# A change to a kernel

A Trainium2 kernel in raw Bass. Each change is traced through the code before it is run; then its result is given, and at the end why.

## The inputs

The reference program's inputs, by name, type and shape:

~~~text
x: float32 [6250, 128]
src: int32 [206250]
dst: int32 [206250]
edge_attr_128: float32 [206250, 128]
L0_gnn_W_w: float32 [128, 128]
L0_gnn_W_b: float32 [128]
L0_gnn_a_w: float32 [256, 1]
L0_gnn_a_b: float32 [1]
L1_gnn_ln_gamma: float32 [128]
L1_gnn_ln_beta: float32 [128]
L1_gnn_phi_w1: float32 [128, 128]
L1_gnn_phi_b1: float32 [128]
L1_gnn_phi_w2: float32 [128, 128]
L1_gnn_phi_b2: float32 [128]
L1_gnn_theta_w: float32 [128, 128]
L1_gnn_theta_b: float32 [128]
L2_gnn_Wl: float32 [128, 128]
L2_gnn_bl: float32 [128]
L2_gnn_Wr: float32 [128, 128]
L2_gnn_br: float32 [128]
L3_gnn_W: float32 [128, 128]
L3_gnn_att_src: float32 [1, 4, 32]
L3_gnn_att_dst: float32 [1, 4, 32]
L3_gnn_bias: float32 [128]
~~~

## The kernel

This version passes the check below. Parts that the changes do not touch are left out, as marked.

~~~python
import concourse.bass as bass
from concourse import mybir
from contextlib import ExitStack
F32 = mybir.dt.float32
I32 = mybir.dt.int32
BF16 = mybir.dt.bfloat16
ALU = mybir.AluOpType
ACT = mybir.ActivationFunctionType
AX = mybir.AxisListType
ENG = mybir.EngineType
P = 128
N, E, D = 6250, 206250, 128
HEADS, HEAD_DIM = 4, 32
NB = -(-N // P)
# ... lines 15 to 17 left out
HALF = 16
PAIRS = HALF // 2
ET = 1616
E_LAST = E - (P - 1) * ET
NPAIR = -(-((E + NB * (2 * P - 1)) // (2 * P)) // (2 * PAIRS)) * 2 * PAIRS
NT = 2 * NPAIR
NH = NT // HALF
NTX = NT + 4 * HALF
SLOTS = NT * P
PAYC = NTX
W = 132
# ... lines 29 to 34 left out
BLOCK_RANGE = "block numbers are clamped to 0..NB-1 where they are made"
# ... lines 36 to 39 left out
class PhaseSemaphores:
    def __init__(self, nc):
        self.nc, self.taken = nc, []
    def __call__(self):
        self.taken.append(self.nc.alloc_semaphore(fresh("sem")))
# ... lines 45 to 49 left out
    def __init__(self, eng, sem, start=0):
        self.eng, self.sem, self.n, self.start = eng, sem, 0, start
    def link(self, ins):
        self.n += 1
        ins.then_inc(self.sem, 1)
        self.eng.wait_ge(self.sem, self.start + self.n)
# ... lines 56 to 59 left out
def gnn_kernel(nc, ins, out):
    es = ExitStack()
    sb = lambda shape, dt=F32: es.enter_context(nc.sbuf_tensor(fresh("buf"), shape, dt))
# ... lines 63 to 68 left out
    with es:
# ... lines 70 to 73 left out
        idx = sb([P, NTX], I32)
# ... lines 75 to 79 left out
        agg = sb([P, NB, W])
# ... lines 81 to 83 left out
        with nc.sbuf_tensor([P, NB, 1], F32) as a_src:
# ... lines 85 to 95 left out
        with nc.sbuf_tensor([P, NB, 2 * HEADS], F32) as seg:
# ... lines 97 to 100 left out
def sort_phase(nc, ins, x_sb, iota, ident, ones, pay_a, pay_b, blk_a, blk_b, listed):
    es = ExitStack()
    sb = lambda shape, dt=F32: es.enter_context(nc.sbuf_tensor(fresh("buf"), shape, dt))
    sem = PhaseSemaphores(nc)
    es.callback(sem.give_back)
    G = HALF // 2
    with es:
        src, dst, eno = sb([P, ET], I32), sb([P, ET], I32), sb([P, ET], I32)
        after = sb([P, ET], I32)
# ... lines 110 to 122 left out
        ps = es.enter_context(nc.psum_tensor(fresh("psum"), [P, 3, 512], F32))
        loaded, made, filled, dve_chain, pool_chain, counted, prefixed, ranked = (sem() for _ in range(8))
        staged, slot_free, out0, out1 = (sem() for _ in range(4))
        rank_a, rank_b, scattering, consts = sem(), sem(), sem(), sem()
        recorded, in_dram, ran, counted_falls, fell, run_known = (sem() for _ in range(6))
        assert PAYC % 4 == 0 and ET % (2 * G) == 0
        with nc.Block() as block:
            @block.sync
            def _(sp):
# ... lines 132 to 151 left out
                with sp.If(1 - scattered):
                    with sp.Fori(0, NPAIR // PAIRS) as i:
                        starts = nc.values_load_multi_w_load_instructions(
                            qfrom[0:1, bass.ds(i * PAIRS, PAIRS)], engines=[ENG.SP], min_val=0, max_val=E,
                            skip_runtime_bounds_check_because="the starts are clamped to 0..E where they are made")[1]
# ... lines 157 to 192 left out
            def _(act):
                n = ET // (2 * G)
                def stage(k):
# ... lines 196 to 319 left out
def load_order(nc, pay, idx, eid, loc):
    with (nc.sbuf_tensor([P, NTX, 4], I32) as rec, nc.semaphore() as loaded, nc.semaphore() as spread, nc.Block() as block):
# ... lines 322 to 335 left out
def load_order_by_dst(nc, pay, ones, blk, idx, loc, first):
    es = ExitStack()
    sb = lambda shape, dt=F32: es.enter_context(nc.sbuf_tensor(fresh("buf"), shape, dt))
    sem = lambda: es.enter_context(nc.semaphore(fresh("sem")))
    HP = NPAIR // 2
    assert HP <= 512
    with es:
        rec, blkf, pair_blk, place, valid, node = sb([P, NTX, 4], I32), sb([1, NPAIR]), sb([P, NPAIR]), sb([P, NT]), sb([P, NT]), sb([P, NT])
        ps = es.enter_context(nc.psum_tensor(fresh("psum"), [P, 2, 512], F32))
        loaded, floated, spread, dve_chain = (sem() for _ in range(4))
        with nc.Block() as block:
# ... lines 347 to 350 left out
            def _(pe):
                pe.wait_ge(floated, 1)
                for k in range(2):
                    last = nc.tensor.matmul(ps[:, k, 0:HP], ones[0:1, :], blkf[:, k * HP:(k + 1) * HP], start=True, stop=True)
# ... lines 355 to 402 left out
    return dict(stage=sb([P, KB, j, P]), hT=sb([P, j, P]), psT=es.enter_context(nc.psum_tensor(fresh("psum"), [P, j, 512], F32)),
                psO=es.enter_context(nc.psum_tensor(fresh("psum"), [P, 512], F32)), staged=sem(), transposed=sem(), turned=sem(),
                produced=sem(), consumed=sem(), j=j)
# ... lines 406 to 416 left out
                t = nc.tensor.transpose(m["psT"][:, j, 0:P], m["stage"][:, k, j, :], ident[:])
# ... lines 418 to 431 left out
def l0_nodes(nc, c, ins, a_src):
    es = ExitStack()
    sb = lambda shape, dt=F32: es.enter_context(nc.sbuf_tensor(fresh("buf"), shape, dt))
    sem = lambda: es.enter_context(nc.semaphore(fresh("sem")))
    tab = c["tab"]
    with es:
        tmp, st, m = sb([P, NB, D]), ln_buffers(sb, sem), mm_buffers(es, nc, sb, sem, 1)
        w, wb, aw = sb([D, D]), sb([P, D]), sb([P, 2, D])
        loaded, stats, dve_chain, tabled, stored, scored = (sem() for _ in range(6))
# ... lines 441 to 479 left out
def onehot(nc, c, oh, tile0):
    return nc.vector.tensor_tensor(oh, bc(c["iota"][:].unsqueeze(1), [P, HALF, P]),
                                   bc(c["loc"][:, bass.ds(tile0, HALF)].unsqueeze(2), [P, HALF, P]), ALU.is_equal)
# ... lines 483 to 485 left out
def pair_blocks(nc, engine, blk, i, h, ahead=0):
    return nc.values_load_multi_w_load_instructions(
        blk[0:1, bass.ds(i * (2 * PAIRS) + (h + ahead) * PAIRS, PAIRS)], engines=[engine], min_val=0, max_val=NB - 1,
        skip_runtime_bounds_check_because=BLOCK_RANGE)[1]
def sum_pairs(nc, ps, oh, rows, width):
    for q in range(PAIRS):
        for s in range(2):
            last = nc.tensor.matmul(ps[:, q // 3, (q % 3) * W:(q % 3) * W + width], oh[:, 2 * q + s, :], rows[:, 2 * q + s, 0:width],
# ... lines 494 to 500 left out
def turn_onehot(nc, c, oh, psT, sg):
    for t in range(4):
        last = nc.tensor.transpose(psT[:, sg % 2, t * P:(t + 1) * P], oh[:, 4 * sg + t, :], c["ident"][:])
    return last
def l0_edges(nc, c, ins, blk, a_src):
    es = ExitStack()
    sb = lambda shape, dt=F32: es.enter_context(nc.sbuf_tensor(fresh("buf"), shape, dt))
    sem = PhaseSemaphores(nc)
    es.callback(sem.give_back)
    agg = c["agg"]
    with es:
        stage, rows, oh = sb([P, 2, HALF], I32), sb([P, 2, HALF, W]), sb([P, 2, HALF, P])
# ... lines 513 to 515 left out
        psT = es.enter_context(nc.psum_tensor(fresh("psum"), [P, 2, 512], F32))
        psE = es.enter_context(nc.psum_tensor(fresh("psum"), [P, 512], F32))
        psM = es.enter_context(nc.psum_tensor(fresh("psum"), [P, 2, 512], F32))
        psA = es.enter_context(nc.psum_tensor(fresh("psum"), [P, 3, 512], F32))
        (loaded, staged, got0, got1, gathering, hot, ohT_ps, ohT_ready, expanded, maxed, max_turned, max_run, max_spread, newmax,
         weights, weighted, summed, scaled, added, dve_chain) = (sem() for _ in range(20))
        got = (got0, got1)
        DV = 6
        with nc.Block() as block:
# ... lines 525 to 539 left out
            def _(act):
# ... lines 541 to 546 left out
                def weigh(n, h):
                    act.wait_ge(newmax, n + 1)
                    nc.scalar.activation(p[:, h, :], e2[:], ACT.Exp, bias=negm[:])
                    nc.scalar.activation(fac[:, h:h + 1], mold[:], ACT.Exp, bias=negm[:]).then_inc(weights, 1)
# ... lines 551 to 564 left out
            def _(pe):
                def spread(n, h, blocks):
                    pe.wait_ge(hot, n + 1)
                    for sg in range(4):
                        if sg >= 2:
                            pe.wait_ge(ohT_ready, 4 * n + (sg - 1))
                        turn_onehot(nc, c, hot16[:, h], psT, sg).then_inc(ohT_ps, 1)
                        if sg >= 1:
                            expand(n, sg - 1, blocks)
                    expand(n, 3, blocks)
# ... lines 575 to 579 left out
                def expand(n, sg, blocks):
                    pe.wait_ge(ohT_ready, 4 * n + (sg + 1))
                    for t in range(4):
                        last = nc.tensor.matmul(psE[:, 4 * sg + t:4 * sg + t + 1], ohT[:, sg % 2, t * P:(t + 1) * P],
                                                flat(a_src[:, bass.ds(blocks[(4 * sg + t) // 2], 1), :]), start=True, stop=True)
                    last.then_inc(expanded, 1)
                b0 = nc.values_load_multi_w_load_instructions(blk[0:1, 0:PAIRS], engines=[ENG.PE], min_val=0, max_val=NB - 1,
                                                              skip_runtime_bounds_check_because=BLOCK_RANGE)[1]
                spread(0, 0, b0)
                maximum(0)
                with pe.Fori(0, NH // 2) as i:
                    for h in range(2):
                        blocks = pair_blocks(nc, ENG.PE, blk, i, h, 1)
# ... lines 593 to 599 left out
            def _(dve):
# ... lines 601 to 610 left out
                def weigh(n, h):
                    lp = Chain(dve, dve_chain, start=n * DV + 5)
                    dve.wait_ge(max_turned, n + 1)
                    lp.link(nc.vector.tensor_reduce(m1[:], psM[0:1, 0, 0:P], AX.X, ALU.max))
                    nc.vector.tensor_tensor(mrun[:], mrun[:], m1[:], ALU.max).then_inc(max_run, 1)
                    dve.wait_ge(max_spread, n + 1)
                    lp.link(nc.vector.tensor_scalar(mold[:], negm[:], -1.0, None, ALU.mult))
                    nc.vector.tensor_scalar(negm[:], psM[:, 1, 0:1], -1.0, None, ALU.mult).then_inc(newmax, 1)
                    dve.wait_ge(weights, n + 1)
                    nc.vector.tensor_tensor(oh[:, h], hot16[:, h], bc(p[:, h, :].unsqueeze(2), [P, HALF, P]), ALU.mult).then_inc(weighted, 1)
                    assert lp.n == DV - 4
# ... lines 622 to 630 left out
                with dve.Fori(0, NH // 2) as i:
                    for h in range(2):
                        scores(2 * i + (h + 1), 1 - h, 256 * i + 256 + 256 * h)
                        onehot(nc, c, hot16[:, h], half_of(i, h, 2)).then_inc(hot, 1)
                        blocks = pair_blocks(nc, ENG.DVE, blk, i, h)
# ... lines 636 to 639 left out
def l0_finish(nc, c):
    agg, x = c["agg"], c["x"]
    es = ExitStack()
    sb = lambda shape, dt=F32: es.enter_context(nc.sbuf_tensor(fresh("buf"), shape, dt))
    sem = lambda: es.enter_context(nc.semaphore(fresh("sem")))
    with es:
        z, zi = sb([P, 1]), sb([P, 1])
        ps = es.enter_context(nc.psum_tensor(fresh("psum"), [P, 512], F32))
        dve_chain, zed, total = sem(), sem(), sem()
# ... lines 649 to 660 left out
def store_phase(nc, x_sb, out):
    with nc.semaphore() as stored, nc.Block() as block:
# ... lines 663 to 671 left out
def l1_nodes(nc, c, ins, table1):
    es = ExitStack()
    sb = lambda shape, dt=F32: es.enter_context(nc.sbuf_tensor(fresh("buf"), shape, dt))
    sem = lambda: es.enter_context(nc.semaphore(fresh("sem")))
# ... lines 676 to 703 left out
def l1_edges(nc, c, ins, blk, table1):
    es = ExitStack()
    sb = lambda shape, dt=F32: es.enter_context(nc.sbuf_tensor(fresh("buf"), shape, dt))
    sem = PhaseSemaphores(nc)
    es.callback(sem.give_back)
    agg, tab, edges = c["agg"], c["tab"], ins["edge_attr_128"]
    G = 4 * P
    with es:
        stage, xn, ea, oh = sb([P, 2, 2, HALF], I32), sb([P, 2, HALF, D]), sb([P, 2, HALF, D]), sb([P, 2, HALF, P])
# ... lines 713 to 715 left out
        psX = es.enter_context(nc.psum_tensor(fresh("psum"), [P, 2, 512], F32))
        psS = es.enter_context(nc.psum_tensor(fresh("psum"), [P, 2, 512], F32))
        psA = es.enter_context(nc.psum_tensor(fresh("psum"), [P, 2, 512], F32))
        (loaded, staged, got0, got1, gathering, hot, ohT_ps, ohT_ready, expanded, partial, s_ready, s_act, sT_ps, sT_ready, h_ps,
         h_ready, theta_ps, biased, msg_ready, summed, added) = (sem() for _ in range(21))
        got = (got0, got1)
        with nc.Block() as block:
# ... lines 723 to 730 left out
            def _(pool):
                with pool.Fori(0, NH // 2) as i:
                    for h in range(2):
                        pool.wait_ge(staged, 2 * i + (h + 1))
                        pool.sem_inc(gathering, 1)
# ... lines 736 to 738 left out
            def _(act):
                act.wait_ge(loaded, 64)
                for h in range(2):
                    nc.scalar.copy(stage[:, h, 0], c["idx"][:, h * HALF:(h + 1) * HALF])
                    nc.scalar.copy(stage[:, h, 1], c["eid"][:, h * HALF:(h + 1) * HALF]).then_inc(staged, 1)
                with act.Fori(0, NH // 2) as i:
                    for h in range(2):
                        n4 = 8 * i + 4 * h
                        for g in range(4):
                            act.wait_ge(ohT_ps, 8 * i + (4 * h + g + 1))
                            if g >= 2:
                                act.wait_ge(expanded, 8 * i + (4 * h + g - 1))
                            nc.scalar.copy(ohT[:, g % 2], psH[:, g % 2]).then_inc(ohT_ready, 1)
# ... lines 752 to 754 left out
                        for g in range(4):
                            act.wait_ge(sT_ps, 8 * i + (4 * h + g + 1))
                            nc.scalar.copy(sT[:, g], psS[:, g % 2]).then_inc(sT_ready, 1)
# ... lines 758 to 764 left out
                        nc.scalar.copy(stage[:, h, 1], c["eid"][:, bass.ds(half_of(i, h, 2), HALF)]).then_inc(staged, 1)
            @block.tensor
            def _(pe):
                pe.wait_ge(loaded, 64)
                with pe.Fori(0, NH // 2) as i:
                    for h in range(2):
                        at = lambda g: 8 * i + (4 * h + g + 1)
                        blocks = pair_blocks(nc, ENG.PE, blk, i, h)
                        def expand(g):
                            pe.wait_ge(ohT_ready, at(g))
                            if g >= 2:
                                pe.wait_ge(s_ready, at(g - 2))
                            for t in range(4):
                                last = nc.tensor.matmul(psX[:, g % 2, t * P:(t + 1) * P], ohT[:, g % 2, t * P:(t + 1) * P],
                                                        flat(tab[:, bass.ds(blocks[(4 * g + t) // 2], 1), 0:D]), start=True, stop=True)
                            last.then_inc(expanded, 1)
# ... lines 781 to 783 left out
                        def theta(g):
                            pe.wait_ge(h_ready, at(g))
                            for t in range(4):
                                last = nc.tensor.matmul(psX[:, g % 2, t * P:(t + 1) * P], hS[:, g % 2, t * P:(t + 1) * P], w2[:],
                                                        start=True, stop=True)
                            last.then_inc(theta_ps, 1)
                        def total(g):
                            pe.wait_ge(msg_ready, at(g))
                            if g >= 2:
                                pe.wait_ge(added, i * (2 * PAIRS) + (h * PAIRS + 2 * (g - 1) + 1))
                            for q in range(2):
                                for k in range(2):
                                    last = nc.tensor.matmul(psA[:, g % 2, q * P:(q + 1) * P], oh[:, h, 4 * g + 2 * q + k, :],
                                                            msg[:, g % 2, (2 * q + k) * P:(2 * q + k + 1) * P], start=(k == 0), stop=(k == 1))
                            last.then_inc(summed, 1)
                        pe.wait_ge(hot, 2 * i + (h + 1))
                        for g in range(4):
                            if g >= 2:
                                pe.wait_ge(ohT_ready, at(g - 2))
                            turn_onehot(nc, c, oh[:, h], psH, g).then_inc(ohT_ps, 1)
# ... lines 804 to 806 left out
                        for g in range(4):
# ... lines 808 to 810 left out
                            for t in range(4):
                                last = nc.tensor.transpose(psS[:, g % 2, t * P:(t + 1) * P], s[:, g % 2, t * P:(t + 1) * P], c["ident"][:])
                            last.then_inc(sT_ps, 1)
# ... lines 814 to 818 left out
                        pe.wait_ge(added, i * (2 * PAIRS) + (h * PAIRS + 1))
# ... lines 820 to 824 left out
                        total(2)
                        total(3)
            @block.vector
            def _(dve):
                nc.vector.memset(agg[:], 0.0).then_inc(added, 1)
                dve.wait_ge(loaded, 64)
                onehot(nc, c, oh[:, 0], 0).then_inc(hot, 1)
                with dve.Fori(0, NH // 2) as i:
                    for h in range(2):
                        at = lambda g: 8 * i + (4 * h + g + 1)
                        blocks = pair_blocks(nc, ENG.DVE, blk, i, h)
# ... lines 836 to 843 left out
                        def add(g):
                            dve.wait_ge(summed, at(g))
                            for q in range(2):
                                dve.wait_ge(added, i * (2 * PAIRS) + (h * PAIRS + 2 * g + q + 1))
                                a = flat(agg[:, bass.ds(blocks[2 * g + q], 1), 0:D])
                                nc.vector.tensor_tensor(a, a, psA[:, g % 2, q * P:(q + 1) * P], ALU.add).then_inc(added, 1)
                        dve.wait_ge(got[h], 512 * i + 512)
                        for g in range(4):
# ... lines 852 to 855 left out
                            dve.wait_ge(expanded, at(g))
                            nc.vector.tensor_tensor(s[:, g % 2], s[:, g % 2], psX[:, g % 2], ALU.add).then_inc(s_ready, 1)
                        onehot(nc, c, oh[:, 1 - h], half_of(i, h, 1)).then_inc(hot, 1)
# ... lines 859 to 866 left out
def l1_finish(nc, c, ins):
    es = ExitStack()
    sb = lambda shape, dt=F32: es.enter_context(nc.sbuf_tensor(fresh("buf"), shape, dt))
    sem = lambda: es.enter_context(nc.semaphore(fresh("sem")))
    tab, agg, x = c["tab"], c["agg"], c["x"]
    with es:
# ... lines 873 to 875 left out
        with nc.Block() as block:
# ... lines 877 to 882 left out
            def _(act):
                act.wait_ge(ready, 1)
                mm_scalar(act, m, lambda k, bl, stage: nc.scalar.activation(stage[:, 0, :], flat(tab[:, bass.ds(bl, 1), 0:D]), ACT.Silu))
# ... lines 886 to 890 left out
            def _(dve):
                ch = Chain(dve, dve_chain)
                ch.link(nc.vector.tensor_tensor(tab[:, :, 0:D], tab[:, :, 0:D], agg[:, :, 0:D], ALU.add))
                dve.wait_ge(loaded, 32)
                ch.link(nc.vector.tensor_tensor(x[:], x[:], bc(b[:].unsqueeze(1), [P, NB, D]), ALU.add))
                dve.sem_inc(ready, 1)
# ... lines 897 to 901 left out
def l2_nodes(nc, c):
    es = ExitStack()
    sb = lambda shape, dt=F32: es.enter_context(nc.sbuf_tensor(fresh("buf"), shape, dt))
    sem = lambda: es.enter_context(nc.semaphore(fresh("sem")))
    tab = c["tab"]
    f = tab[:, :, 0:D]
    with es:
        tmp, st = sb([P, NB, D]), ln_buffers(sb, sem)
        dve_chain, tabled, stored = (sem() for _ in range(3))
        with nc.Block() as block:
# ... lines 912 to 920 left out
            def _(dve):
                ch = Chain(dve, dve_chain)
                ln_stats(ch, None, c["x"][:], tmp, st)
                ch.link(nc.vector.memset(tab[:, :, D:W], 1.0))
                norm_nodes(ch, nc, st, c["x"][:], f)
                ch.link(nc.vector.tensor_scalar(f, f, 0.0, None, ALU.max))
                dve.sem_inc(tabled, 1)
def l2_edges(nc, c, blk):
    es = ExitStack()
    sb = lambda shape, dt=F32: es.enter_context(nc.sbuf_tensor(fresh("buf"), shape, dt))
    sem = lambda: es.enter_context(nc.semaphore(fresh("sem")))
    agg = c["agg"]
    with es:
        stage, rows, oh = sb([P, 2, HALF], I32), sb([P, 2, HALF, W]), sb([P, 2, HALF, P])
        psA = es.enter_context(nc.psum_tensor(fresh("psum"), [P, 2, 3, 512], F32))
        staged, got0, got1, gathering, hot, summed, added = (sem() for _ in range(7))
        got = (got0, got1)
        with nc.Block() as block:
            @block.gpsimd
            def _(pool):
                with pool.Fori(0, NH // 2) as i:
                    for h in range(2):
                        pool.wait_ge(staged, 2 * i + (h + 1))
                        pool.sem_inc(gathering, 1)
                        gather_half(nc, pool, c["table"], stage[:, h], rows[:, h], got[h], W)
            @block.scalar
            def _(act):
                for h in range(2):
                    nc.scalar.copy(stage[:, h], c["idx"][:, h * HALF:(h + 1) * HALF]).then_inc(staged, 1)
                with act.Fori(0, NH // 2) as i:
                    for h in range(2):
                        act.wait_ge(summed, 2 * i + (h + 1))
                        nc.scalar.copy(stage[:, h], c["idx"][:, bass.ds(half_of(i, h, 2), HALF)]).then_inc(staged, 1)
            @block.tensor
            def _(pe):
                with pe.Fori(0, NH // 2) as i:
                    for h in range(2):
                        pe.wait_ge(hot, 2 * i + (h + 1))
                        pe.wait_ge(got[h], 256 * i + 256)
                        sum_pairs(nc, psA[:, h], oh[:, h], rows[:, h], D + 1).then_inc(summed, 1)
            @block.vector
            def _(dve):
                nc.vector.memset(agg[:], 0.0).then_inc(added, 1)
                onehot(nc, c, oh[:, 0], 0).then_inc(hot, 1)
                with dve.Fori(0, NH // 2) as i:
                    for h in range(2):
                        dve.wait_ge(added, i * (2 * PAIRS) + (h * PAIRS + 1))
                        onehot(nc, c, oh[:, 1 - h], half_of(i, h, 1)).then_inc(hot, 1)
                        blocks = pair_blocks(nc, ENG.DVE, blk, i, h)
                        dve.wait_ge(summed, 2 * i + (h + 1))
                        add_pairs(nc, dve, agg, psA[:, h], blocks, D + 1, added, i, h)
def l2_finish(nc, c, ins):
    es = ExitStack()
    sb = lambda shape, dt=F32: es.enter_context(nc.sbuf_tensor(fresh("buf"), shape, dt))
    sem = lambda: es.enter_context(nc.semaphore(fresh("sem")))
    tab, agg, x = c["tab"], c["agg"], c["x"]
    o, mean = tab[:, :, 0:D], agg[:, :, 0:D]
    sh = [P, NB, D]
    with es:
# ... lines 980 to 983 left out
        with nc.Block() as block:
# ... lines 985 to 991 left out
            def _(act):
                act.wait_ge(ready, 1)
                def fill(k, b, stage):
                    nc.scalar.copy(stage[:, 0, :], flat(tab[:, bass.ds(b, 1), 0:D]))
                    return nc.scalar.copy(stage[:, 1, :], flat(agg[:, bass.ds(b, 1), 0:D]))
# ... lines 997 to 1004 left out
            def _(dve):
                ch = Chain(dve, dve_chain)
                ch.link(nc.vector.tensor_scalar(deg[:].unsqueeze(2), agg[:, :, D:D + 1], 1.0, None, ALU.max))
# ... lines 1008 to 1011 left out
                dve.sem_inc(ready, 1)
# ... lines 1013 to 1026 left out
assert HEADS * HW == W
def heads(ap):
    return ap.rearrange("p t (h k) -> p t h k", h=HEADS)
def features(rows):
    return heads(rows)[:, :, :, 0:HEAD_DIM]
def scores_of(rows):
    return heads(rows)[:, :, :, HEAD_DIM:HW].rearrange("p t h o -> p t (h o)")
def l3_nodes(nc, c, ins, seg):
    es = ExitStack()
    sb = lambda shape, dt=F32: es.enter_context(nc.sbuf_tensor(fresh("buf"), shape, dt))
    sem = lambda: es.enter_context(nc.semaphore(fresh("sem")))
    tab = c["tab"]
    with es:
        tmp, st, m = sb([P, NB, D]), ln_buffers(sb, sem), mm_buffers(es, nc, sb, sem, 1)
        w, wT, att, low = sb([D, D]), sb([D, D]), sb([P, 2, D]), sb([1, W])
        psW = es.enter_context(nc.psum_tensor(fresh("psum"), [P, 512], F32))
        loaded, stats, dve_chain, tabled, stored, w_turned, w_ready = (sem() for _ in range(7))
        with nc.Block() as block:
# ... lines 1045 to 1055 left out
            def _(act):
                ln_sqrt(nc, act, st, 1)
                act.wait_ge(stats, 1)
                mm_scalar(act, m, lambda k, b, stage: nc.scalar.activation(
                    stage[:, 0, :], flat(c["x"][:, bass.ds(b, 1), :]), ACT.Relu,
# ... lines 1061 to 1068 left out
            def _(dve):
                ch = Chain(dve, dve_chain)
                ch.link(nc.vector.memset(low[:], 0.0))
                ch.link(nc.vector.memset(low[:].rearrange("o (h k) -> o h k", h=HEADS)[:, :, HEAD_DIM:HW], NEG))
                dve.wait_ge(w_turned, 1)
                nc.vector.tensor_copy(wT[:], psW[:, 0:D]).then_inc(w_ready, 1)
                ln_stats(ch, None, c["x"][:], tmp, st)
                dve.sem_inc(stats, 1)
                dve.wait_ge(loaded, 48)
                mm_vector(nc, dve, m, lambda b, ps, i, k: nc.vector.tensor_copy(
                    tab[:, bass.ds(b, 1), :].rearrange("p b (h k) -> p (b h) k", h=HEADS)[:, :, 0:HEAD_DIM],
                    ps.rearrange("p (h k) -> p h k", h=HEADS)).then_inc(m["consumed"], 1))
                dve.wait_ge(m["consumed"], NB)
                for k, score in enumerate((scores_of(tab[:]), seg[:, :, 0:HEADS])):
                    ch.link(nc.vector.tensor_tensor(heads(tmp[:]), features(tab[:]), bc(heads(att[:, k:k + 1]), [P, NB, HEADS, HEAD_DIM]), ALU.mult))
                    ch.link(nc.vector.tensor_reduce(score, heads(tmp[:]), AX.X, ALU.add))
                dve.sem_inc(tabled, 1)
                mx = seg[:, :, HEADS:]
                ch.link(nc.vector.tensor_tensor(mx, scores_of(tab[:]), seg[:, :, 0:HEADS], ALU.add))
                ch.link(nc.vector.scalar_tensor_tensor(mx, mx, SLOPE, mx, ALU.mult, ALU.max))
                ch.link(nc.vector.tensor_copy(c["agg"][:], tab[:]))
                ch.link(nc.vector.memset(scores_of(c["agg"][:]), 1.0))
def l3_edges(nc, c, blk, seg, first):
# ... lines 1092 to 1101 stand in the diff
        packed, packedT = sb([P, 2, P]), sb([P, 2, P], BF16)
# ... lines 1103 to 1117 stand in the diff
        tile_of = lambda i, h: i * (R * HALF) + h * HALF
        def blocks_of(engine, i, h):
            return nc.values_load_multi_w_load_instructions(
                blk[0:1, bass.ds(first_of(i, h), PAIRS)], engines=[engine], min_val=0, max_val=NB - 1,
                skip_runtime_bounds_check_because=BLOCK_RANGE)[1]
        with nc.Block() as block:
            @block.gpsimd
            def _(pool):
                def gather(m, s):
                    pool.wait_ge(staged, m + 1)
# ... lines 1128 to 1137 stand in the diff
                    act.wait_ge(ohT_ps, 4 * m + (g + 1))
# ... lines 1139 to 1145 stand in the diff
                def have(m, blocks):
                    act.wait_ge(maxed, 8 * m + 1)
# ... lines 1148 to 1183 stand in the diff
                    if g:
                        pe.wait_ge(ohT_ready, 4 * m + g)
                    for t in range(4):
                        last = nc.tensor.transpose(psT[:, t * P:(t + 1) * P], oh[:, s, 4 * g + t, :], c["ident"][:])
                    last.then_inc(ohT_ps, 1)
                def begin(m, s):
                    pe.wait_ge(packs, m + 1)
                    pe.wait_ge(hot, m + 1)
                    nc.tensor.transpose(psK[:, 0:P], packed[:, 0], c["ident"][:])
                    nc.tensor.transpose(psK[:, P:2 * P], packed[:, 1], c["ident"][:]).then_inc(pack_ps, 1)
                    turn(m, s, 0)
                def score(m, g, beginning=False):
                    pe.wait_ge(ohT_ready, 4 * m + (g + 1))
                    for q in (2 * g, 2 * g + 1):
                        if q >= 2 or not beginning:
                            pe.wait_ge(reduced, 8 * m + (q - 1))
                        for k in range(2):
                            t = 2 * q + k
                            o = psQ[:, q % 2, k, :]
                            e = ohT16[:, g % 2, (t % 4) * P:(t % 4 + 1) * P]
                            nc.tensor.matmul(o.rearrange("p (k e) -> p k e", k=HEADS), bar[:], bc(e.unsqueeze(1), [P, HEADS, P]),
                                             start=True, stop=False)
                            for j in range(HEADS):
                                last = nc.tensor.matmul(o[:, j * P:(j + 1) * P], pick[:, (t % 8) * HEADS + j, :], packedT[:, t // 8, :],
                                                        start=False, stop=(j == HEADS - 1))
                        last.then_inc(scored, 1)
# ... lines 1210 to 1223 stand in the diff
                for g in range(4):
                    if g < 3:
                        turn(0, 0, g + 1)
                    score(0, g, beginning=True)
                with pe.Fori(0, NH // R) as i:
                    for h in range(R):
                        n, m, s = R * i + h, R * i + (h + 1), (h + 1) % R
# ... lines 1231 to 1248 stand in the diff
                    dve.wait_ge(got[s], rows_at)
                    lp = Chain(dve, splitting, start=m * 5)
                    sc = scores_of(rows[:, s]).rearrange("p (g t) k -> p g t k", g=2)
                    as_t = lambda b: b.rearrange("p g (t k) -> p g t k", k=HEADS)
                    lp.link(nc.vector.tensor_copy(as_t(part[:]), sc))
                    nc.vector.tensor_copy(packed[:, :, 0:K], part[:])
                    lp.link(nc.vector.tensor_tensor(as_t(rest[:]), sc, as_t(part[:]), ALU.subtract))
                    lp.link(nc.vector.tensor_copy(part[:], rest[:]))
                    nc.vector.tensor_copy(packed[:, :, K:2 * K], part[:])
                    lp.link(nc.vector.tensor_tensor(rest[:], rest[:], part[:], ALU.subtract))
                    lp.link(nc.vector.tensor_copy(part[:], rest[:]))
                    nc.vector.tensor_copy(packed[:, :, 2 * K:3 * K], part[:]).then_inc(packs, 1)
                def reduce(m, q):
                    dve.wait_ge(scored, 8 * m + (q + 1))
                    nc.vector.tensor_reduce(best[:, q], psQ[:, q % 2].rearrange("p s (k e) -> p k s e", k=HEADS),
                                            AX.XY, ALU.max).then_inc(reduced, 1)
                def raise_max(m, blocks):
                    lp = Chain(dve, raising, start=m * 2)
                    dve.wait_ge(had, m + 1)
                    dve.wait_ge(reduced, 8 * m + 8)
                    lp.link(nc.vector.tensor_tensor(best[:], best[:], now[:, :, 0:HEADS], ALU.add))
                    lp.link(nc.vector.scalar_tensor_tensor(best[:], best[:], SLOPE, best[:], ALU.mult, ALU.max))
                    for q in range(PAIRS):
                        dve.wait_ge(maxed, 8 * m + (q + 1))
                        a = flat(seg[:, bass.ds(blocks[q], 1), HEADS:])
                        nc.vector.tensor_tensor(a, a, best[:, q], ALU.max).then_inc(maxed, 1)
                def drop(m, first_pair):
                    dve.wait_ge(renewed, m + 1)
                    lp = Chain(dve, dropping, start=m)
                    lp.link(nc.vector.tensor_tensor(fall[:], now[:, :, HEADS:], new[:], ALU.subtract))
                    nc.vector.tensor_tensor(fall[:], fall[:], bc(first[:, bass.ds(first_pair, PAIRS)].unsqueeze(2), [P, PAIRS, HEADS]),
                                            ALU.mult).then_inc(fell, 1)
                def score(n, h):
                    dve.wait_ge(expanded, n + 1)
                    lp = Chain(dve, weighing, start=n * 2)
                    lp.link(nc.vector.tensor_tensor(z[:], psE[:, :, 0:HEADS], scores_of(rows[:, h]), ALU.add))
                    lp.link(nc.vector.scalar_tensor_tensor(z[:], z[:], SLOPE, z[:], ALU.mult, ALU.max))
                    nc.vector.tensor_tensor(z[:], z[:], psE[:, :, HEADS:], ALU.subtract).then_inc(zed, 1)
                def weigh(n, h):
                    dve.wait_ge(weights, n + 1)
                    f = features(rows[:, h])
                    nc.vector.tensor_tensor(f, f, bc(heads(rows[:, h])[:, :, :, HEAD_DIM:HW], [P, HALF, HEADS, HEAD_DIM]), ALU.mult).then_inc(weighted, 1)
                def add(n, pairs, blocks):
                    for q in pairs:
                        a = agg[:, bass.ds(blocks[q], 1), :].rearrange("p b (h k) -> p (b h) k", h=HEADS)
                        dve.wait_ge(added, 16 * n + (2 * q + 1))
                        nc.vector.tensor_tensor(a, a, bc(factor[:, q, :].unsqueeze(2), [P, HEADS, HW]), ALU.mult).then_inc(added, 1)
                        dve.wait_ge(added, 16 * n + (2 * q + 2))
                        nc.vector.tensor_tensor(a, a, sums(q).rearrange("p (h k) -> p h k", h=HEADS), ALU.add).then_inc(added, 1)
                nc.vector.memset(packed[:], 0.0).then_inc(cleared, 1)
                dve.wait_ge(cleared, 1)
                ch = Chain(dve, cleared, start=1)
                ch.link(nc.vector.tensor_tensor(picks[:], c["ident"][:, 0:K], c["ident"][:, K:2 * K], ALU.add))
                ch.link(nc.vector.tensor_tensor(picks[:], picks[:], c["ident"][:, 2 * K:3 * K], ALU.add))
                ch.link(nc.vector.tensor_copy(pick[:], bc(picks[:].unsqueeze(2), [P, K, P])))
# ... lines 1304 to 1341 stand in the diff
          nc.semaphore("l3_loaded") as loaded, nc.semaphore("l3_chain") as dve_chain, nc.Block() as block):
        @block.sync
        def _(sp):
            sp.dma_start(bias[:], row_of(ins["L3_gnn_bias"]).broadcast_to([P, D])).then_inc(loaded, 16)
        @block.vector
        def _(dve):
            ch = Chain(dve, dve_chain)
            ch.link(nc.vector.reciprocal(inv[:], scores_of(agg[:])))
            sums = features(agg[:])
            ch.link(nc.vector.tensor_tensor(sums, sums, bc(inv[:].unsqueeze(3), [P, NB, HEADS, HEAD_DIM]), ALU.mult))
            ch.link(nc.vector.tensor_tensor(heads(x[:]), heads(x[:]), sums, ALU.add))
            dve.wait_ge(loaded, 16)
            ch.link(nc.vector.tensor_tensor(x[:], x[:], bc(bias[:].unsqueeze(1), [P, NB, D]), ALU.add))
_INS = ["x", "src", "dst", "edge_attr_128", "L0_gnn_W_w", "L0_gnn_W_b", "L0_gnn_a_w", "L0_gnn_a_b", "L1_gnn_ln_gamma",
        "L1_gnn_ln_beta", "L1_gnn_phi_w1", "L1_gnn_phi_b1", "L1_gnn_phi_w2", "L1_gnn_phi_b2", "L1_gnn_theta_w",
        "L1_gnn_theta_b", "L2_gnn_Wl", "L2_gnn_bl", "L2_gnn_Wr", "L2_gnn_br", "L3_gnn_W", "L3_gnn_att_src",
        "L3_gnn_att_dst", "L3_gnn_bias"]
def kernel(**inputs):
    import numpy as np
    import concourse.bacc as bacc
    from concourse.bass_utils import run_bass_kernel_spmd as run
# ... lines 1363 to 1372 left out
~~~

## The check

Each version is built for the chip and then run in the instruction-level simulator with its race detector on. The run must end, and the outputs must be finite and agree with the reference within bounds. A version can fail by a data race, a semaphore race, a deadlock, NaN or inf, wrong values, a read of memory that it has not written, or a refusal by the build. The simulator fills memory that was never written with NaN and refuses most reads of bytes that still belong to an earlier tile. The race detector takes semaphore waits and drains, with what follows from them, as order. Queue order serves between TensorE's matmuls and transposes, except in the row-tile case below; on another engine it does not order a compute instruction's write after an earlier compute instruction's read, whatever the distance. It also counts as data races, when nothing orders them, two engines on one PSUM bank and 32-partition quadrant, reads included; two matmuls from different row tiles of one tiling mode into one bank and quadrant; and two Pool instructions in which different Q7 cores both read or both write the same 16 partitions, the cores being counted from each operand's start partition. A wait on an engine's compute instruction covers its earlier compute instructions. Most reads of SBUF or PSUM bytes last written under another tensor's name are refused, padding included.

## Change 1, to the kernel above

~~~diff
--- before.py
+++ after.py
@@ -1092,10 +1092,10 @@
     es = ExitStack()
     sb = lambda shape, dt=F32: es.enter_context(nc.sbuf_tensor(fresh("buf"), shape, dt))
     sem = lambda: es.enter_context(nc.semaphore(fresh("sem")))
-    agg, S, R = c["agg"], 2 * HEADS, 3
+    agg, S, R = c["agg"], 2 * HEADS, 4
     K = HALF // 2 * HEADS
     turned = flat(c["tab"][:])
-    assert NH % R == 0 and R * HALF * P <= NB * W
+    assert NH % R == 0 and 2 * HALF * P <= NB * W
     with es:
         stage, rows, oh = sb([P, R, HALF], I32), sb([P, R, HALF, W]), sb([P, R, HALF, P])
         ohT16 = sb([P, 2, 4 * P], BF16)
@@ -1103,15 +1103,16 @@
         pick, bar, picks = sb([P, K, P], BF16), sb([P, P], BF16), sb([P, K])
         part, rest = sb([P, 2, K], BF16), sb([P, 2, K])
         best, now, new = sb([P, PAIRS, HEADS]), sb([P, PAIRS, S]), sb([P, PAIRS, HEADS])
+        before = sb([1, NH // R * PAIRS], I32)
         fall, factor, z = sb([P, PAIRS, HEADS]), sb([P, PAIRS, HEADS]), sb([P, HALF, HEADS])
         psT = es.enter_context(nc.psum_tensor(fresh("psum"), [P, 512], F32))
         psK = es.enter_context(nc.psum_tensor(fresh("psum"), [P, 512], F32))
         psQ = es.enter_context(nc.psum_tensor(fresh("psum"), [P, 2, 2, 512], F32))
         psA = es.enter_context(nc.psum_tensor(fresh("psum"), [P, 2, 512], F32))
         psE = psK[:, 2 * P:2 * P + HALF * S].rearrange("p (t k) -> p t k", k=S)
-        (staged, got0, got1, got2, gathering, hot, packs, pack_ps, pack_ready, ohT_ps, ohT_ready, scored, reduced, maxed, cleared, consts,
-         splitting, raising, weighing, had, renewed, dropping, fell, factored, expanded, zed, weights, weighted, summed, added) = (sem() for _ in range(30))
-        got = (got0, got1, got2)
+        (staged, got0, got1, got2, got3, gathering, hot, packs, pack_ps, pack_ready, ohT_ps, ohT_ready, scored, reduced, maxed, cleared, consts,
+         splitting, raising, weighing, had, renewed, dropping, fell, expanded, zed, weights, weighted, summed_six, summed_two, added) = (sem() for _ in range(31))
+        got = (got0, got1, got2, got3)
         sums = lambda q: psA[:, q // 3 % 2, (q % 3) * W:(q % 3 + 1) * W]
         halves_got = lambda i, h: 256 * i + 256 * (h // R + 1)
         first_of = lambda i, h: i * (R * PAIRS) + h * PAIRS
@@ -1128,10 +1129,9 @@
                     pool.sem_inc(gathering, 1)
                     gather_half(nc, pool, c["table"], stage[:, s], rows[:, s], got[s], W)
                 gather(0, 0)
-                gather(1, 1)
                 with pool.Fori(0, NH // R) as i:
                     for h in range(R):
-                        gather(R * i + (h + 2), (h + 2) % R)
+                        gather(R * i + (h + 1), (h + 1) % R)
             @block.scalar
             def _(act):
                 def turn(m, s, g):
@@ -1139,7 +1139,7 @@
                     if g >= 2:
                         act.wait_ge(scored, 8 * m + 2 * (g - 1))
                     nc.scalar.copy(ohT16[:, g % 2], psT[:])
-                    nc.scalar.copy(turned[:, (s * 4 + g) * 4 * P:(s * 4 + g + 1) * 4 * P], psT[:]).then_inc(ohT_ready, 1)
+                    nc.scalar.copy(turned[:, (s % 2 * 4 + g) * 4 * P:(s % 2 * 4 + g + 1) * 4 * P], psT[:]).then_inc(ohT_ready, 1)
                 def pack(m):
                     act.wait_ge(pack_ps, m + 1)
                     nc.scalar.copy(flat(packedT[:]), psK[:, 0:2 * P]).then_inc(pack_ready, 1)
@@ -1148,36 +1148,36 @@
                     for q in range(PAIRS):
                         last = nc.scalar.copy(now[:, q, :], flat(seg[:, bass.ds(blocks[q], 1), :]))
                     last.then_inc(had, 1)
-                def renew(m, blocks):
-                    act.wait_ge(maxed, 8 * m + 9)
+                def renew(n, blocks):
+                    act.wait_ge(maxed, 8 * n + 9)
                     for q in range(PAIRS):
                         last = nc.scalar.copy(new[:, q, :], flat(seg[:, bass.ds(blocks[q], 1), HEADS:]))
                     last.then_inc(renewed, 1)
-                    act.wait_ge(fell, m + 1)
-                    nc.scalar.activation(factor[:], fall[:], ACT.Exp).then_inc(factored, 1)
-                for s in range(R):
+                for s in range(R - 1):
                     nc.scalar.copy(stage[:, s], c["idx"][:, s * HALF:(s + 1) * HALF]).then_inc(staged, 1)
                 b0 = blocks_of(ENG.Activation, 0, 0)
                 pack(0)
                 for g in range(4):
                     turn(0, 0, g)
                 have(0, b0)
-                renew(0, b0)
                 with act.Fori(0, NH // R) as i:
+                    blocks = blocks_of(ENG.Activation, i, 0)
                     for h in range(R):
                         n, m, s = R * i + h, R * i + (h + 1), (h + 1) % R
                         pack(m)
                         turn(m, s, 0)
                         turn(m, s, 1)
+                        renew(n, blocks)
+                        turn(m, s, 2)
+                        turn(m, s, 3)
                         act.wait_ge(zed, n + 1)
                         nc.scalar.activation(scores_of(rows[:, h]), z[:], ACT.Exp).then_inc(weights, 1)
-                        turn(m, s, 2)
-                        turn(m, s, 3)
+                        act.wait_ge(fell, n + 1)
+                        nc.scalar.activation(factor[:], fall[:], ACT.Exp)
                         blocks = blocks_of(ENG.Activation, i, h + 1)
                         have(m, blocks)
-                        act.wait_ge(summed, 2 * n + 2)
-                        nc.scalar.copy(stage[:, h], c["idx"][:, bass.ds(tile_of(i, h + R), HALF)]).then_inc(staged, 1)
-                        renew(m, blocks)
+                        act.wait_ge(summed_two, n + 1)
+                        nc.scalar.copy(stage[:, (h + 3) % R], c["idx"][:, bass.ds(tile_of(i, h + 3), HALF)]).then_inc(staged, 1)
             @block.tensor
             def _(pe):
                 def turn(m, s, g):
@@ -1210,14 +1210,15 @@
                 def spread(n, h, blocks):
                     pe.wait_ge(maxed, 8 * n + 9)
                     for t in range(HALF):
-                        last = nc.tensor.matmul(psE[:, t, :], turned[:, (h * HALF + t) * P:(h * HALF + t + 1) * P],
+                        last = nc.tensor.matmul(psE[:, t, :], turned[:, (h % 2 * HALF + t) * P:(h % 2 * HALF + t + 1) * P],
                                                 flat(seg[:, bass.ds(blocks[t // 2], 1), :]), start=True, stop=True)
                     last.then_inc(expanded, 1)
-                def total(h, pairs):
+                def total(h, pairs, summed):
                     for q in pairs:
                         for k in range(2):
                             last = nc.tensor.matmul(sums(q), oh[:, h, 2 * q + k, :], rows[:, h, 2 * q + k, :], start=(k == 0), stop=(k == 1))
                     last.then_inc(summed, 1)
+                pe.sem_inc(summed_six, 1)
                 pe.wait_ge(consts, 1)
                 begin(0, 0)
                 pe.wait_ge(pack_ready, 1)
@@ -1231,18 +1232,20 @@
                         blocks = blocks_of(ENG.PE, i, h)
                         begin(m, s)
                         pe.wait_ge(pack_ready, m + 1)
-                        spread(n, h, blocks)
                         for g in range(2):
                             turn(m, s, g + 1)
                             score(m, g)
+                        pe.wait_ge(added, 16 * n + 7)
+                        total((h + 3) % R, (6, 7), summed_two)
+                        spread(n, h, blocks)
                         turn(m, s, 3)
-                        pe.wait_ge(weighted, n + 1)
-                        pe.wait_ge(added, 16 * n + 1)
-                        total(h, range(6))
                         score(m, 2)
                         score(m, 3)
-                        pe.wait_ge(added, 16 * n + 7)
-                        total(h, (6, 7))
+                        pe.wait_ge(weighted, n + 1)
+                        pe.wait_ge(added, 16 * n + 17)
+                        total(h, range(6), summed_six)
+                pe.wait_ge(added, 16 * NH + 7)
+                total(R - 1, (6, 7), summed_two)
             @block.vector
             def _(dve):
                 def split(m, s, rows_at):
@@ -1304,38 +1307,50 @@
                 nc.vector.tensor_scalar(bar[:], c["ident"][:], -1.0, BIG, ALU.add, ALU.mult).then_inc(consts, 1)
                 dve.sem_inc(maxed, 1)
                 dve.sem_inc(added, 1)
+                nc.vector.memset(psA[:], 0.0)
+                nc.vector.memset(factor[:], 1.0)
+                nc.vector.memset(rows[:, R - 1, 12:], 0.0)
+                nc.vector.memset(oh[:, R - 1, 12:], 0.0)
+                ch.link(nc.vector.memset(before[:], 0))
+                ch.link(nc.vector.tensor_copy(before[:, PAIRS:].rearrange("o (i q) -> o i q", q=PAIRS),
+                                              blk[:, 0:NPAIR].rearrange("o (i r) -> o i r", r=R * PAIRS)[:, 0:NH // R - 1, (R - 1) * PAIRS:]))
                 onehot(nc, c, oh[:, 0], 0).then_inc(hot, 1)
                 onehot(nc, c, oh[:, 1], HALF).then_inc(hot, 1)
                 split(0, 0, 256)
                 for q in range(PAIRS):
                     reduce(0, q)
+                split(1, 1, 256)
                 raise_max(0, blocks_of(ENG.DVE, 0, 0))
-                split(1, 1, 256)
-                drop(0, 0)
                 with dve.Fori(0, NH // R) as i:
-                    blocks = blocks_of(ENG.DVE, i, 0)
+                    back = [nc.values_load_multi_w_load_instructions(
+                        before[0:1, bass.ds(i * PAIRS, PAIRS)], engines=[ENG.DVE], min_val=0, max_val=NB - 1,
+                        skip_runtime_bounds_check_because=BLOCK_RANGE)[1]]
                     for h in range(R):
                         n, m, s = R * i + h, R * i + (h + 1), (h + 1) % R
                         reduce(m, 0)
                         reduce(m, 1)
-                        score(n, h)
+                        dve.wait_ge(summed_six, n + 1)
+                        add(n, range(6), back[h])
                         reduce(m, 2)
                         reduce(m, 3)
-                        weigh(n, h)
-                        onehot(nc, c, oh[:, (h + 2) % R], tile_of(i, h + 2)).then_inc(hot, 1)
+                        dve.wait_ge(summed_two, n + 1)
+                        add(n, (6, 7), back[h])
+                        drop(n, first_of(i, h))
+                        score(n, h)
                         reduce(m, 4)
                         reduce(m, 5)
-                        dve.wait_ge(factored, n + 1)
-                        dve.wait_ge(summed, 2 * n + 1)
-                        add(n, range(6), blocks)
+                        weigh(n, h)
                         reduce(m, 6)
                         reduce(m, 7)
                         split(m + 1, (h + 2) % R, halves_got(i, h + 2))
-                        dve.wait_ge(summed, 2 * n + 2)
-                        add(n, (6, 7), blocks)
-                        blocks = blocks_of(ENG.DVE, i, h + 1)
-                        raise_max(m, blocks)
-                        drop(m, first_of(i, h + 1))
+                        onehot(nc, c, oh[:, (h + 2) % R], tile_of(i, h + 2)).then_inc(hot, 1)
+                        if h == 0:
+                            back.append(blocks_of(ENG.DVE, i, 0))
+                        back.append(blocks_of(ENG.DVE, i, h + 1))
+                        raise_max(m, back[-1])
+                dve.wait_ge(summed_six, NH + 1)
+                dve.wait_ge(summed_two, NH + 1)
+                add(NH, range(PAIRS), blocks_of(ENG.DVE, NH // R - 1, R - 1))
 def l3_finish(nc, c, ins):
     agg, x = c["agg"], c["x"]
     with (nc.sbuf_tensor("l3_bias", [P, D], F32) as bias, nc.sbuf_tensor("l3_inverse", [P, NB, HEADS], F32) as inv,
~~~

### Trace

1. Hunks in order.
 - Setup: `R` goes from 3 to 4, and the assert becomes `2 * HALF * P <= NB * W`. `stage`, `rows` and `oh` grow to four slots.
 - Allocation: adds `before`, `got3`, `summed_six` and `summed_two`; drops `factored` and `summed`.
 - Pool: `gather(1, 1)` is removed, and the loop gathers half n+1 where it gathered n+2.
 - ScalarE: `turned` is indexed by `s % 2`; `renew(n)` moves between turns; `factor` is signalled to nobody; the refill of `stage` is for half n+3.
 - TensorE: `spread` moves later; the last two pairs of a half are summed one trip later; a tail sums them for the last half.
 - VectorE: new memsets of `psA`, `factor`, and tiles 12 to 15 of `rows` and `oh` in slot 3; `before` is built; the adds are a half late; a tail adds the last half.

2. Constants. NB = 49, and (206250 + 49·255) // 256 = 854, so NPAIR = 864, NT = 1728, NH = 108, NTX = 1792. NH % 4 = 0 gives 27 trips. The assert is 4096 <= 6468. `tile_of(26, 6)` = 1760, ending at 1776, inside 1792. `first_of(26, 4)` = 864, the same furthest start as the old `first_of(35, 3)`. The bounds hold.

3. Space and semaphores. Slot growth is 64 + 8448 + 8192 B, and `before` has 216 int32, 864 B: about 17.2 KiB. The unseen common buffers prevent an exact total, but with them it comes to roughly 190 KB, well under the Trainium skill's 208 KiB usable. The name list has 31 entries for `range(31)`. PSUM stays at 1+1+4+2 = 8 banks.

4. Does the half-late add start from defined data? `before[0:8]` is 0. The copy takes blk's view [1, 27, 32], rows 0..25, columns 24..31, which is 208 values for 208 places. `psA` is zeroed and `factor` is 1, so the first add gives agg·1+0 on block 0. The wait inside `ch.link(nc.vector.memset(before[:], 0))` covers the preceding memsets, and the next link covers the copy.

5. Does the sum protocol advance? `pe.sem_inc(summed_six, 1)` lets trip 0's `add(0, range(6), ...)` pass. `added` starts at 1 and is 7 after q = 2, which opens `total((h + 3) % R, (6, 7), summed_two)` into bank 0 while q = 3..5 read bank 1. At 13, VectorE waits `summed_two >= 1`, and adds to 17, which opens the six-pair total. A middle trip, n = 50, needs 807 and 817, reached the same way. No second TensorE increment of `summed_six` can meet the first wait, because it needs `added >= 17`, which lies after that wait.

6. Is `factor` ordered without `factored`? ScalarE writes it in trip n after `fell`, which follows all of `add(n, ...)` on VectorE. Its next reader is `add(n+1, ...)`, preceded by `reduce(m, 0)` waiting on `scored`. That score waits `ohT_ready`, raised by a ScalarE turn queued behind the factor activation, and a wait on an engine's compute instruction covers its earlier compute instructions. Both directions are ordered.

7. Does `turned` with two slots survive? Half m's turn writes slot m % 2, last read by `spread` of m-2. ScalarE's turn waits `ohT_ps` from the TensorE transpose of m, issued after that spread, so the write follows the read. `spread(n)` is itself behind the `ohT_ready` waits of half n.

8. Is slot 3 safe at the start, and are the slots safe later? Gather 3 needs `staged >= 4`, which ScalarE raises after `summed_two >= 1`; TensorE's zero-tile sum needed `added >= 7`, after the VectorE memsets. In general the refill at trip n names half n+3, slot (n-1) % 4, after the last sums of n-1. `onehot` of n+2 overwrites half n-2, whose last sums VectorE waited for one trip earlier. These accesses are covered.

9. `seg`, `now` and `new`: `renew(n)` reads `seg` after `maxed >= 8n+9`; `raise_max(m)` waits `had`, which ScalarE raises after both `renew(n)` and `have(m)`. `have(m)` overwrites `now` after `fell >= n+1`. `spread(n)`'s read is finished through `expanded` in `score`. Ordered.

10. Is every gather that a reader waits for issued? Pool issues `gather(0, 0)` and then `gather(R * i + (h + 1), (h + 1) % R)` for n = 0..107: halves 0 to 108, 109 in all. VectorE does `split(0, 0, 256)`, `split(1, 1, 256)` and in the loop `split(m + 1, (h + 2) % R, halves_got(i, h + 2))`, with m + 1 = n + 2: halves 2 to 109, so 110 in all.

11. The first trips. `split(1, 1, 256)` is met by the loop's first gather: `staged` is 3 at once from `range(R - 1)`, and Pool needs 2. At n = 0, `split(2, 2, 256)` is met by the gather for n = 1, which needs `staged >= 3`. At n = 1, half 3 needs `staged >= 4`, raised by ScalarE at the end of trip 0 after `summed_two >= 1` and `have(1)`. That `have` needs only `maxed >= 9`, from `raise_max(0)`. No cycle there.

12. A middle trip. At n = 50 (i = 12, h = 2), `split(52, 0, 256*14)` needs halves 0, 4, ..., 52 of slot 0, which is 14 gathers; Pool's trip n = 51 issues half 52 once `staged >= 53`, the value after ScalarE's trip 49. It passes.

13. The last trip, i = 26, h = 3, n = 107. `split(109, 1, halves_got(26, 5))` has `rows_at` = 256·26 + 256·2 = 7168, waited at `dve.wait_ge(got[s], rows_at)` on `got1`. Slot 1 receives halves 1, 5, ..., 105: 27 gathers. The body of `gather_half` is left out, but a half counts 256, as `split(0, 0, 256)` after one gather shows. `got1` ends at 27·256 = 6912.

14. Can anything else raise `got1`? The pool body is printed whole: after its loop comes `@block.scalar`. `staged` reaches 3 + 108 = 111, enough for half 109, but no instruction gathers it. The removed `gather(1, 1)` was what shifted the old loop to n+2 and reached 109. VectorE therefore stops before the last `raise_max` and the tail add.

15. The others then: ScalarE's last `have` needs `maxed >= 865`, which `raise_max(107)` already gave at the end of trip 106. TensorE's tail needs `added >= 16·108 + 7`, which the stopped VectorE never reaches. The block cannot end.

16. Weighing: no unordered access or unwritten read came up in the printed lines, and values before the last trip look consistent. The missing gather of half 109 leaves VectorE waiting for 7168 with 6912 at most, on every schedule. The forecast is a hang.

Verdict before the run: it deadlocks (chance of passing: 3 in 100).

### Result

The version deadlocked.

~~~text
DeadlockException: Deadlock detected!
simulate(): machine quiescent with 22 timeline(s) still parked — deadlock:
  The program has branches, so an instruction said to be still to come may never run.
  Core 0: DVE is stuck at I-8678 (TensorCopy, kernel.py:1256): sem_312 (Sem175) is 6912 and must be >= 7168. Everything found on this core that adds to it has run; PL I-5104 (DMACopy, kernel.py:485) is the last in program order.
  Core 0: PE is stuck at I-7328 (Matmult, kernel.py:1219): sem_340 (Sem203) is 1729 and must be >= 1735. DVE I-7550 (TensorTensor, kernel.py:1298) adds 1 on each pass of its loop, and DVE is stuck in that loop at I-8678; 79 more instructions would add to it.
  Core 0: PL is stuck at I-8941 (EventSemaphore): barrier_Pool_Activation_PE_DVE_SP_gather (Sem96) is 2 and must be >= 4. ACT I-8960 (Drain) would add 1, but comes 1 instruction after I-8933, where ACT is stuck; 9 more instructions would add to it.
  Core 0: SP is s
~~~

## Trying a fix

Steps 10, 13 and 14 found it: `got1` (`sem_312`) stands at 6912 of the 7168 that `split(109, 1, ...)` needs, with no Pool gather left. `PE` at 1729 of 1735 is the tail of step 15. Half 109 needs one gather after the loop; this keeps the new loop offset.

~~~diff
--- before.py
+++ after.py
@@ -1133,4 +1133,5 @@
                     for h in range(R):
                         gather(R * i + (h + 1), (h + 1) % R)
+                gather(NH + 1, (NH + 1) % R)
             @block.scalar
             def _(act):
~~~

The tail gather waits for `staged` at 110 of 111 and fills slot 1, bringing `got1` to 28·256 = 7168. The refill of trip 106 wrote its indices after `summed_two` reached 107, so the sums of half 105 have left the slot. Tiles 1744 to 1759 lie inside NTX. VectorE then reaches `added` 1729 + 6 in its tail, freeing TensorE. The remaining risk is a race or wrong value in that unrun tail; `had` orders its read of `factor`. Chance of passing: 88 in 100.

The patched version deadlocked.

~~~text
DeadlockException: Deadlock detected!
simulate(): machine quiescent with 21 timeline(s) still parked — deadlock:
  Core 0: PE waits for DVE, DVE waits for PE.
  The program has branches, so an instruction said to be still to come may never run.
  Core 0: PE is stuck at I-7378 (Matmult, kernel.py:1220): sem_340 (Sem203) is 1729 and must be >= 1735. DVE I-8899 (TensorTensor, kernel.py:1299) would add 1, but comes 2 instructions after I-8889, where DVE is stuck; 15 more instructions would add to it.
  Core 0: DVE is stuck at I-8889 (TensorLoad, kernel.py:1121): sem_339 (Sem202) is 108 and must be >= 109. PE I-7381 (Matmult, kernel.py:1220) would add 1, but comes 3 instructions after I-7378, where PE is stuck.
[cut]
~~~

### A second try, on top of the first

The first fault is gone: the wait for 7168 passes and the loop ends. A second fault, hidden by it, now shows in the tail. `sem_340`, `added`, is 1729 = 1 + 16·108; the TensorE tail waits for 16·NH + 7 = 1735 before `total(R - 1, (6, 7), summed_two)`. Those six increments come from pairs 0 to 2 of the VectorE tail. VectorE stands before them at `sem_339`, `summed_two`, which the 108 loop trips left at 108, while `dve.wait_ge(summed_two, NH + 1)` asks for 109. Only that stalled sum adds the last one, so the two wait in a circle. The change set this off by putting both waits before `add(NH, range(PAIRS), ...)`. The tail has to follow the loop's order: six pairs, then the `summed_two` wait, then two pairs. Lowering the TensorE count instead would overwrite bank 0 before its sums are read. The message is cut after these two engines.

~~~diff
--- before.py
+++ after.py
@@ -1351,6 +1351,8 @@
                         raise_max(m, back[-1])
                 dve.wait_ge(summed_six, NH + 1)
+                blocks = blocks_of(ENG.DVE, NH // R - 1, R - 1)
+                add(NH, range(6), blocks)
                 dve.wait_ge(summed_two, NH + 1)
-                add(NH, range(PAIRS), blocks_of(ENG.DVE, NH // R - 1, R - 1))
+                add(NH, (6, 7), blocks)
 def l3_finish(nc, c, ins):
     agg, x = c["agg"], c["x"]
~~~

VectorE now raises `added` from 1729 to 1735 after pair 2, TensorE sums the last two pairs into bank 0 while pairs 3 to 5 read bank 1, and `summed_two` reaches 109. The final adds end at 1745. The block numbers are loaded once and serve both calls. No new buffer or semaphore appears. The risk is a wrong value or race in what runs after this block, which no run has reached. Chance of passing: 90 in 100.

The patched version passed the check.

The last run confirms that the block ends and the values hold with both edits in place; the patched version was not run on a chip. The first edit was also run alone, the second was not. The first forecast's "VectorE then reaches `added` 1729 + 6 in its tail" was false: it stopped before those adds. The patch cures both faults and keeps the half-late sums and the one-ahead gathers. Letting Pool gather two ahead again would also supply half 109, but it would leave the tail's fault in place.

## Why change 1 failed

The rule comes from the code and the messages: a wait for at least a count passes only if enough increments can still reach it. Before the change Pool gathered as far ahead as VectorE split, through `gather(1, 1)` and a loop at n+2, so the last split had its rows.

The second fault has its own rule: no engine may wait for an increment that its partner can give only after work standing behind that wait. Before the change each half was summed and added within its own trip, so there was no tail to order. The first wait is short by count and the second fault is a circle of waits, both on every schedule, so a chip would hang too.

The trace in hindsight. The forecast was right, by the right cause. Steps 10 and 13 decided it, and the recount holds.

Step 5 ran the sum protocol only for the first and a middle trip. Step 15's "which the stopped VectorE never reaches" is true, yet it blames the stop. The run with half 109 gathered showed that VectorE, no longer stopped there, still does not reach that count. The trace missed that second cycle, and so did the first try's forecast. Step 6 has a gap of the same kind: its chain through `reduce(m, 0)` does not reach the tail's add, which no later `reduce` precedes. There the wait for `had` in `raise_max(108)` orders the read of `factor`, so its conclusion holds, and the patched version passed.

Step 3's "roughly 190 KB" is a guess over left-out buffers; the version did build and run. The 256 per half in step 13 rested on left-out `gather_half`, and the first message bears it out.

To carry over. When a change moves a prefetch or delays sums by one half, count the last index produced against the last waited for, and walk the tail after the loop, checking that no wait stands before increments that its partner needs in order to meet that same wait.
